# A change to a kernel

A Trainium2 kernel in Tile for eight cores. Each change is traced through the code before it is run; then its result is given, and at the end why.

## The reference

~~~python
import numpy as np
import jax
import jax.numpy as jnp
def _softmax(x, axis=-1):
    return jax.nn.softmax(x, axis=axis)
def _gelu(x):
    return jax.nn.gelu(x, approximate=True)
def _silu(x):
    return jax.nn.silu(x)
def _sigmoid(x):
    return jax.nn.sigmoid(x)
def _layernorm(x, axis=-1, eps=1e-5):
    m = jnp.mean(x, axis=axis, keepdims=True)
    v = jnp.var(x, axis=axis, keepdims=True)
    return (x - m) / jnp.sqrt(v + eps)
def _scatter_add(tgt, idx, src, axis=0):
    return tgt.at[idx].add(src)
def _segment_sum(src, seg, n):
    return jax.ops.segment_sum(src, seg, n)
kernel_name = 'mk_adj_ffn_d1_adj_512_6ccd2b'
def setup_float32(seed: int = 0):
    np.random.seed(seed)
    _w = jnp.asarray
    def _rec_inputs():
        import jax
        import jax.numpy as jnp
        _gk = jax.random.key(0)
        x = -0.0002928 + 1 * jax.random.normal(jax.random.fold_in(_gk, 1), (3327, 512), jnp.float32)
        _a = jax.random.bernoulli(jax.random.fold_in(_gk, 2), 0.00480914, (3327, 3327))
        _a = jnp.logical_or(_a, jnp.swapaxes(_a, -1, -2))
        _a = jnp.logical_or(_a, jnp.eye(3327, dtype=bool))
        _af = _a.astype(jnp.float32)
        _af = _af * jax.random.uniform(jax.random.fold_in(_gk, 3), (3327, 3327), jnp.float32, 0.05, 1)
        adj = _af
        return x, adj
    x, adj = _rec_inputs()
    def _L0_gnn_setup():
        import jax, jax.numpy as jnp
        import numpy as np
        N = 8192
        IN_C = 512
        OUT_C = 512
        key = jax.random.key(0)
        k1, k2, k3 = jax.random.split(key, 3)
        x = jax.random.normal(k1, (N, IN_C), dtype=jnp.float32)
        adj = jax.random.uniform(k2, (N, N), dtype=jnp.float32)
        w = jax.random.uniform(k3, (IN_C, OUT_C), dtype=jnp.float32)
        return {'x': x, 'adj': adj, 'w': w}
    _L0_gnn_all = _L0_gnn_setup()
    _L0_gnn_in = {k: v for k, v in _L0_gnn_all.items() if k in ('w', )}
    del _L0_gnn_all
    def _L0_ffn_setup():
        import jax, jax.numpy as jnp
        import numpy as np
        E = 8
        TOP_K = 2
        D = 512
        H = 1024
        B, S = (16, 4096)
        key = jax.random.key(0)
        ks = jax.random.split(key, 10)
        sd = lambda fan_in: 1.0 / np.sqrt(fan_in)
        x = jax.random.normal(ks[0], (B, S, D), dtype=jnp.float32)
        gw1 = jax.random.uniform(ks[1], (D, D // 2), jnp.float32, -sd(D), sd(D))
        gb1 = jnp.zeros((D // 2,), jnp.float32)
        gw2 = jax.random.uniform(ks[2], (D // 2, E), jnp.float32, -sd(D // 2), sd(D // 2))
        gb2 = jnp.zeros((E,), jnp.float32)
        we1 = jax.random.uniform(ks[3], (E, D, H), jnp.float32, -sd(D), sd(D))
        be1 = jnp.zeros((E, H), jnp.float32)
        we2 = jax.random.uniform(ks[4], (E, H, D), jnp.float32, -sd(H), sd(H))
        be2 = jnp.zeros((E, D), jnp.float32)
        return {'x': x, 'gw1': gw1, 'gb1': gb1, 'gw2': gw2, 'gb2': gb2, 'we1': we1, 'be1': be1, 'we2': we2, 'be2': be2}
    _L0_ffn_all = _L0_ffn_setup()
    _L0_ffn_in = {k: v for k, v in _L0_ffn_all.items() if k in ('gw1', 'gb1', 'gw2', 'gb2', 'we1', 'be1', 'we2', 'be2', )}
    del _L0_ffn_all
    return {
        "x": x,
        "adj": adj,
        "L0_gnn_w": _L0_gnn_in["w"],
        "L0_ffn_gw1": _L0_ffn_in["gw1"],
        "L0_ffn_gb1": _L0_ffn_in["gb1"],
        "L0_ffn_gw2": _L0_ffn_in["gw2"],
        "L0_ffn_gb2": _L0_ffn_in["gb2"],
        "L0_ffn_we1": _L0_ffn_in["we1"],
        "L0_ffn_be1": _L0_ffn_in["be1"],
        "L0_ffn_we2": _L0_ffn_in["we2"],
        "L0_ffn_be2": _L0_ffn_in["be2"],
    }
def reference_float32(x, adj, L0_gnn_w, L0_ffn_gw1, L0_ffn_gb1, L0_ffn_gw2, L0_ffn_gb2, L0_ffn_we1, L0_ffn_be1, L0_ffn_we2, L0_ffn_be2):
    import jax
    import jax.numpy as jnp
    def _L0_gnn_ref(x, adj, w):
        import jax, jax.numpy as jnp
        import numpy as np
        N = 8192
        IN_C = 512
        OUT_C = 512
        A = adj + jnp.eye(adj.shape[0], dtype=adj.dtype)
        deg = jnp.sum(A, axis=1)
        d_inv_sqrt = jax.lax.rsqrt(deg)
        A_hat = A * d_inv_sqrt[:, None] * d_inv_sqrt[None, :]
        mm_1 = A_hat @ x
        return jax.nn.elu(mm_1 @ w)
    def _L0_ffn_ref(x, gw1, gb1, gw2, gb2, we1, be1, we2, be2):
        import jax, jax.numpy as jnp
        import numpy as np
        E = 8
        TOP_K = 2
        D = 512
        H = 1024
        B, S = (16, 4096)
        b, s, d = x.shape
        xf = x.reshape(-1, d)
        T = xf.shape[0]
        gate_logits = jax.nn.relu(xf @ gw1 + gb1) @ gw2 + gb2
        gate_weights = jax.nn.softmax(gate_logits, axis=-1)
        top_w, top_idx = jax.lax.top_k(gate_weights, TOP_K)
        top_w = jax.nn.softmax(top_w, axis=-1)
        combine = jnp.zeros((T, E), dtype=xf.dtype)
        combine = combine.at[jnp.arange(T)[:, None], top_idx].add(top_w)
        out = jnp.zeros_like(xf)
        for e in range(E):
            h = jax.nn.gelu(xf @ we1[e] + be1[e], approximate=False)
            y = h @ we2[e] + be2[e]
            out = out + combine[:, e:e + 1] * y
        return out.reshape(b, s, d)
    x = x + _L0_gnn_ref(_layernorm(x, axis=-1), adj, L0_gnn_w)
    x = x + _L0_ffn_ref((_layernorm(x, axis=-1))[None], L0_ffn_gw1, L0_ffn_gb1, L0_ffn_gw2, L0_ffn_gb2, L0_ffn_we1, L0_ffn_be1, L0_ffn_we2, L0_ffn_be2)[0]
    return x
_drawn_inputs = setup_float32
def setup_float32(seed=0):
    import zlib
    import numpy as np
    out = dict(_drawn_inputs(seed))
    spreads = {'L0_ffn_gb1': (0.0, 0.1),
     'L0_ffn_gb2': (0.0, 0.1),
     'L0_ffn_be1': (0.0, 0.468),
     'L0_ffn_be2': (0.0, 0.1)}
    factors = {}
    for name, (base, spread) in spreads.items():
        noise = np.random.default_rng([zlib.crc32(name.encode()), seed]).standard_normal(out[name].shape)
        drawn = base * np.exp(spread * noise) if base else spread * noise
        out[name] = jnp.asarray(drawn.astype(out[name].dtype))
    for name, factor in factors.items():
        out[name] = (out[name] * factor).astype(out[name].dtype)
    return out
def setup_inputs():
    return {k: jnp.asarray(v).astype(jnp.bfloat16) for k, v in setup_float32(0).items()}
def reference(**inputs):
    out = reference_float32(**{k: v.astype(jnp.float32) for k, v in inputs.items()})
    return jax.tree.map(lambda v: v.astype(jnp.bfloat16), out)
~~~

## The kernel

This version passes the check below. Parts that the changes do not touch are left out, as marked.

~~~python
import concourse.bass as bass
import concourse.tile as tile
from concourse import mybir
from concourse.libnrt import PhysicalAddress, get_dma_mask_from_physical, logical_to_physical_core_id
BF = mybir.dt.bfloat16
F32 = mybir.dt.float32
U32 = mybir.dt.uint32
I32 = mybir.dt.int32
AF = mybir.ActivationFunctionType
OP = mybir.AluOpType
AX = mybir.AxisListType
ET = mybir.EngineType
N = 3327
D = 512
T = 416
P4 = 104
NC26 = 26
E = 8
H = 1024
NS = 208
NMIN = 56
WARM0 = 0
G8 = [list(range(8))]
ORDER = list(range(8))
def input_shard_spec():
    return {}
def kernel(tc, ins, outs):
# ... lines 28 to 36 left out
    with ExitStack() as st:
        st.enter_context(tc.manual_schedule(engines={ET.SP, ET.PE, ET.DVE, ET.Activation, ET.Pool}))
        cst = st.enter_context(tc.sbuf_pool(name="cst", bufs=1))
        wpool = st.enter_context(tc.sbuf_pool(name="wpool", bufs=1))
        pk = st.enter_context(tc.sbuf_pool(name="pk", bufs=1))
        psp = st.enter_context(tc.psum_pool(name="psp", bufs=1))
        PS = psp.tile([128, 8, 512], F32, name="PS")
        def B(b, p, n):
            return PS[0:p, b, 0:n]
        def Bh(b, p, n):
            return PS[0:p, b, :].bitcast(BF)[:, 0:n]
        W01 = wpool.tile([128, 2, 8192], BF, name="W01")
        We = {0: W01[:, 0, :], 1: W01[:, 1, :]}
        for e in range(2, 8):
            We[e] = wpool.tile([128, 8192], BF, name=f"We{e}")[:]
        W1 = {e: We[e][:, 0:4096].rearrange("p (c n) -> p c n", c=4) for e in range(E)}
        W2 = {e: We[e][:, 4096:8192].rearrange("p (c n) -> p c n", c=8) for e in range(E)}
        A = [We[4 + k // 2][0:P4, (k % 2) * 4096:(k % 2) * 4096 + N + 1] for k in range(4)]
        def xt(c, p0=0, p1=128):
            return We[6 + c // 13][p0:p1, (c % 13) * 512:(c % 13) * 512 + 512]
        ph = ExitStack()
        pa = ph.enter_context(tc.sbuf_pool(name="pa", bufs=1))
        tmp = ph.enter_context(tc.sbuf_pool(name="tmp", bufs=2))
        nc.scalar.preload_act_table_set("natural_log_exp_and_others")
        adjv = adj[bass.ds(base, T), :].rearrange("(p k) c -> p k c", k=4)
        xo = pk.tile([P4, 4, D], BF, name="xo")
# ... lines 63 to 69 left out
        brow = pa.tile([66, 128], BF, name="brow")
# ... lines 71 to 75 left out
        ones = cst.tile([128, 128], BF, name="ones")
        nc.vector.memset(ones[:], 1.0)
        ident = cst.tile([128, 128], BF, name="ident")
        nc.gpsimd.affine_select(out=ident[:], in_=ones[:], pattern=[[-1, 128]], base=0,
                                channel_multiplier=1, compare_op=OP.is_equal, fill=0.0)
        one1 = cst.tile([128, 1], F32, name="one1")
        nc.vector.memset(one1[:], 1.0)
        eps1 = cst.tile([128, 1], F32, name="eps1")
        nc.vector.memset(eps1[:], 1e-5)
        nhalf = cst.tile([128, 1], F32, name="nhalf")
        nc.gpsimd.memset(nhalf[:], -0.5)
        zw = cst.tile([128, 512], BF, name="zw")
# ... lines 88 to 90 left out
        hks = pk.tile([128, 4, 4 * NS + P4], BF, name="hks")
        nc.vector.memset(hks[:, :, 4 * NS:4 * NS + P4], 0.0)
        onef = pa.tile([P4, 128], F32, name="onef")
        nc.vector.memset(onef[:], 1.0)
        nc.scalar.dma_start(out=We[7][127:128, 0:12 * 512], in_=xl[:, 13 * 512:25 * 512])
        def loadx(c0, c1):
            w0 = (c0 % 13) * 512
            nc.sync.dma_start(out=We[6 + c0 // 13][0:127, w0:w0 + (c1 - c0) * 512], in_=xv[:, c0 * 512:c1 * 512])
# ... lines 99 to 101 left out
        g2 = pa.tile([128, 2, 8], BF, name="g2")
        nc.scalar.dma_start(out=g2[:], in_=gw2[:, :].rearrange("(c p) n -> p c n", p=128))
        b2row = pa.tile([1, 8], BF, name="b2row")
        nc.scalar.dma_start(out=b2row[:], in_=gb2[:].rearrange("(o n) -> o n", o=1))
        be2s = pk.tile([8, D], BF, name="be2s")
        nc.scalar.dma_start(out=be2s[:], in_=be2[:, :])
        wg = pa.tile([128, 4, D], BF, name="wg")
        g1 = pa.tile([128, 4, 256], BF, name="g1")
        sel = cst.tile([128, 2], F32, name="sel")
        nc.gpsimd.iota(sel[:], pattern=[[1, 2]], base=0, channel_multiplier=0, allow_small_or_imprecise_dtypes=True)
        tt = cst.tile([P4, 4], F32, name="tt")
        nc.gpsimd.iota(tt[:], pattern=[[1, 4]], base=0, channel_multiplier=4, allow_small_or_imprecise_dtypes=True)
        i17 = cst.tile([P4, 17], F32, name="i17")
        nc.gpsimd.iota(i17[:], pattern=[[26, 17]], base=0, channel_multiplier=0, allow_small_or_imprecise_dtypes=True)
        i26 = cst.tile([P4, 26], F32, name="i26")
        nc.gpsimd.iota(i26[:], pattern=[[1, 26]], base=0, channel_multiplier=0, allow_small_or_imprecise_dtypes=True)
        iota8 = cst.tile([P4, 8], F32, name="iota8")
        nc.gpsimd.iota(iota8[:], pattern=[[1, 8]], base=0, channel_multiplier=0, allow_small_or_imprecise_dtypes=True)
        tri = cst.tile([128, 128], BF, name="tri")
        nc.gpsimd.affine_select(out=tri[:], in_=ones[:], pattern=[[1, 128]], base=0,
                                channel_multiplier=-1, compare_op=OP.is_gt, fill=0.0)
        iotas = cst.tile([128, NS], BF, name="iotas")
        nc.gpsimd.iota(iotas[:], pattern=[[1, NS]], base=0, channel_multiplier=0,
                       allow_small_or_imprecise_dtypes=True)
        shv = cst.tile([128, 1], F32, name="shv")
        nc.vector.tensor_copy(shv[:], sel[:, bass.ds(sh, 1)])
        nc.vector.tensor_scalar(out=tt[:], in0=tt[:], scalar1=shv[0:P4, 0:1], scalar2=None, op0=OP.subtract)
        ge = cst.tile([P4, 4, 17], F32, name="ge")
        Lq = cst.tile([P4, 4, 16], F32, name="Lq")
        qv = cst.tile([P4, 4], F32, name="qv")
        Rc = cst.tile([P4, 4, 26], F32, name="Rc")
# ... lines 133 to 139 left out
        mv = pa.tile([P4, 2, 2], F32, name="mv")
        vr = pa.tile([P4, 4], F32, name="vr")
        nm = pa.tile([P4, 4], F32, name="nm")
        rv = pa.tile([P4, 4], F32, name="rv")
        for k in range(2):
            bs = pa.tile([P4, 6], F32, name=f"bs{k}")
# ... lines 146 to 152 left out
        Rr = pa.tile([P4, 4, 26, 2], F32, name="Rr")
        def rstd():
            nc.vector.tensor_scalar(out=nm[:, 0:2], in0=mv[:, :, 0], scalar1=-1.0, scalar2=None, op0=OP.mult)
            nc.scalar.activation(out=rv[:, 0:2], in_=mv[:, :, 1], func=AF.Ln, bias=eps1[0:P4, :])
            nc.scalar.activation(out=rv[:, 2:4], in_=vr[:, 2:4], func=AF.Ln, bias=eps1[0:P4, :], scale=1.0 / D)
            nc.scalar.activation(out=rv[:], in_=rv[:], func=AF.Exp, scale=-0.5)
        def relay():
            nc.vector.tensor_tensor(out=nm[:], in0=nm[:], in1=rv[:], op=OP.mult)
            for t, v in ((0, rv), (1, nm)):
                nc.vector.tensor_tensor(out=Rr[:, :, :, t], in0=Rc[:],
                                        in1=v[:].rearrange("p (k o) -> p k o", o=1).broadcast_to([P4, 4, 26]), op=OP.mult)
        ATr = pk.tile([128, 10816], BF, name="ATr")
        AT = [ATr[:, h * 5408:(h + 1) * 5408].rearrange("p (c k t) -> p c k t", c=NC26, k=2) for h in range(2)]
        GR = [(k, c0, c1) for k in range(4) for (c0, c1) in ((0, 9), (9, 18), (18, 26))]
        degp = pa.tile([P4, 5], F32, name="degp")
        dv = pk.tile([P4, 4], F32, name="dv")
        so = pa.tile([P4, 4, 2], F32, name="so")
        loc = pa.tile([16, 52], F32, name="loc")
        stj = pa.tile([128, NC26, 2], F32, name="stj")
        dg = tmp.tile([P4, 4, P4], F32, name="dg", tag="ex")
        drow = pa.tile([128, 4, P4], F32, name="drow")
        bT = pk.tile([128, 66], F32, name="bT")
        def ptv(i):
            k, c0, c1 = GR[i]
            return Bh((0, 1, 2, 3, 6, 7)[i % 6], 128, (c1 - c0) * P4).rearrange("p (c t) -> p c t", t=P4)
        def trans(i):
            k, c0, c1 = GR[i]
            Av = A[k].rearrange("p (q c) -> p q c", c=26)
            pt = ptv(i)
            for c in range(c0, c1):
                nc.tensor.transpose(pt[:, c - c0, :], Av[:, :, c], ident[0:P4, 0:P4])
        def evac(i, eng):
            k, c0, c1 = GR[i]
            o = AT[k // 2][:, c0:c1, k % 2, :]
            if eng == "v":
                nc.vector.tensor_copy(o, ptv(i))
            else:
                nc.scalar.copy(o, ptv(i))
        def rowsum(k, a, b, col):
            nc.vector.tensor_scalar(out=We[2][0:P4, a:b], in0=A[k][:, a:b], scalar1=1.0, scalar2=None, op0=OP.mult,
                                    op1=OP.add, accum_out=degp[:, col:col + 1])
        def warm(n, b):
            for _ in range(n):
                nc.tensor.matmul(B(b, 128, 512), lhsT=zero, rhs=zw[:], start=True, stop=True)
        def dsend():
            nc.vector.tensor_tensor(out=degp[:, 3:4], in0=degp[:, 3:4], in1=degp[:, 4:5], op=OP.add)
            nc.scalar.activation(out=dv[:], in_=degp[:, 0:4], func=AF.Ln, bias=one1[0:P4, :])
            nc.scalar.activation(out=dv[:], in_=dv[:], func=AF.Exp, scale=-0.5)
            nc.vector.tensor_tensor(out=Rr[:], in0=Rr[:],
                                    in1=dv[:].rearrange("p (k a b) -> p k a b", a=1, b=1).broadcast_to([P4, 4, 26, 2]),
                                    op=OP.mult)
            pq = B(5, 16, 52)
            for k in range(4):
                nc.tensor.matmul(pq, lhsT=Lq[:, k, :], rhs=Rr[:, k].rearrange("p a b -> p (a b)"),
                                 start=(k == 0), stop=(k == 3))
            nc.vector.tensor_copy(loc[:], pq)
        rowsum(0, 0, N + 1, 0)
        for i in range(3):
            trans(i)
            evac(i, "s")
        rowsum(1, 0, N + 1, 1)
        rstd()
        for i in range(3, 6):
            trans(i)
            evac(i, "s")
        rowsum(2, 0, N + 1, 2)
        relay()
        for i in range(6, 8):
            trans(i)
            evac(i, "s")
        trans(8)
        rowsum(3, 0, 1664, 3)
        rowsum(3, 1664, N + 1, 4)
        trans(9)
        trans(10)
        dsend()
        trans(11)
        evac(8, "v")
        nc.vector.memset(xt(13, 0, 1)[:, 0:2], 0.0)
        loadx(13, 17)
        loadx(17, 22)
        loadx(22, 26)
        nc.sync.dma_start(out=wg[:], in_=gw[:, :].rearrange("(c p) n -> p c n", p=128))
        nc.sync.dma_start(out=g1[:], in_=gw1[:, :].rearrange("(c p) n -> p c n", p=128))
        evac(9, "s")
        evac(10, "v")
        evac(11, "s")
        pb = Bh(4, 128, 66)
        nc.tensor.transpose(pb, brow[:], ident[0:66, 0:66])
        nc.scalar.copy(bT[:], pb)
        nc.vector.tensor_tensor(out=so[:, :, 0], in0=dv[:], in1=rv[:], op=OP.mult)
        nc.vector.tensor_tensor(out=so[:, :, 1], in0=dv[:], in1=nm[:], op=OP.mult)
        for k in range(4):
            nc.vector.tensor_scalar(out=dg[:, k, :], in0=ident[0:P4, 0:P4], scalar1=dv[:, k:k + 1], scalar2=None,
                                    op0=OP.mult)
        warm(WARM0, 4)
        stf = stj[:].rearrange("p a b -> p (a b)")
        with tc.collective(replica_groups=G8, shared_outs=[stf], sems=1) as cc:
            (recv,) = cc.sems
            inc = cc.remote_dma_broadcast_einops(stf, loc[:], remote_sem=recv, repeat="R q f -> S (R q) f")
            cc.wait_inc(recv, inc, acquire=[stf])
        def loadw(e):
            nc.sync.dma_start(out=W1[e], in_=we1[e, :, :].rearrange("(c p) n -> p c n", p=128))
            nc.sync.dma_start(out=W2[e], in_=we2[e, :, :].rearrange("(c p) n -> p c n", p=128))
        for e in range(6):
            loadw(e)
        xso = [We[6 + k // 3][0:P4, 6656 + (k % 3) * 512:6656 + (k % 3) * 512 + 512] for k in range(4)]
        for k in range(4):
            nc.gpsimd.tensor_scalar(out=xso[k], in0=xo[:, k, :], scalar1=so[:, k, 0:1],
                                    scalar2=so[:, k, 1:2], op0=OP.mult, op1=OP.add)
        for c in range(NC26):
            if c % 4 == 3:
                nc.scalar.activation(out=xt(c), in_=xt(c), func=AF.Identity,
                                     bias=stj[:, c, 1:2], scale=stj[:, c, 0:1])
            else:
                nc.vector.tensor_scalar(out=xt(c), in0=xt(c), scalar1=stj[:, c, 0:1],
                                        scalar2=stj[:, c, 1:2], op0=OP.mult, op1=OP.add)
        x1 = pk.tile([P4, 4, D], F32, name="x1")
        CT = pk.tile([P4, 4, 2, P4], BF, name="CT")
        Ck = pk.tile([P4, 4, NS], BF, name="Ck")
        C2 = pk.tile([P4, NS], BF, name="C2")
        cbf = pk.tile([P4, 4, 8], BF, name="cbf")
        wv = pk.tile([P4, 2, 4], F32, name="wv")
        s12 = pk.tile([P4, 2, 4], F32, name="s12")
        rows = [pk.tile([1, 32], I32, name=f"row{h}") for h in range(2)]
        mT = pa.tile([128, 4, T], BF, name="mT")
        hk = pa.tile([P4, 4, D], BF, name="hk")
        hT = pa.tile([128, 4, 4, P4], BF, name="hT")
        mx = pa.tile([P4, 4, 8], F32, name="mx")
        mi = pa.tile([P4, 4, 8], U32, name="mi")
        mif = pa.tile([P4, 4, 2], F32, name="mif")
        m1 = pa.tile([P4, 4, 8], BF, name="m1")
        gt = pa.tile([P4, 4, 8], BF, name="gt")
        cats = [pa.tile([P4, 4, 8], BF, name=f"cat{h}") for h in range(2)]
        MMo = pa.tile([P4, 2, 8], BF, name="MMo")
        sl = pa.tile([P4, 8], F32, name="sl")
        Gk = pa.tile([P4, 4, NS], BF, name="Gk")
        gT1 = pa.tile([128, 4, 2, P4], BF, name="gT1")
        bs2 = pa.tile([P4, 4, 6], F32, name="bs2")
        mvk = pa.tile([P4, 4, 2], F32, name="mvk")
        r2 = pa.tile([P4, 4], F32, name="r2")
        exs = {}
        def MM(k):
            return cats[k // 2][:, 3, :] if k % 2 == 0 else MMo[:, k // 2, :]
        def mTe(k):
            h = k // 2
            b = 4 - 4 * h
            nc.vector.tensor_tensor(out=mT[:, :, k * P4:(k + 1) * P4], in0=PS[:, b:b + 4, (k % 2) * P4:(k % 2 + 1) * P4],
                                    in1=drow[:, k:k + 1, :].broadcast_to([128, 4, P4]), op=OP.mult)
        def mmx(k):
            for dc in range(4):
                nc.tensor.matmul(B(4 + k % 2, P4, D), lhsT=mT[:, dc, k * P4:(k + 1) * P4], rhs=wg[:, dc, :],
                                 start=(dc == 0), stop=(dc == 3))
        def exA(k):
            exs[k] = tmp.tile([P4, D], F32, name="ex")
            nc.scalar.activation(out=exs[k][:], in_=B(4 + k % 2, P4, D), func=AF.Exp)
        def elV(k):
            nc.vector.scalar_tensor_tensor(out=x1[:, k, :], in0=B(4 + k % 2, P4, D), scalar=0.0, in1=xo[:, k, :],
                                           op0=OP.max, op1=OP.add)
            nc.vector.scalar_tensor_tensor(out=x1[:, k, :], in0=exs[k][:], scalar=1.0, in1=x1[:, k, :],
                                           op0=OP.min, op1=OP.add)
            nc.vector.bn_stats(out=bs2[:, k, :], in_=x1[:, k, :])
            nc.vector.bn_aggr(out=mvk[:, k, :], in_=bs2[:, k, :])
        def rsA(k):
            nc.scalar.activation(out=r2[:, k:k + 1], in_=mvk[:, k, 1:2], func=AF.Ln, bias=eps1[0:P4, :])
            nc.scalar.activation(out=r2[:, k:k + 1], in_=r2[:, k:k + 1], func=AF.Exp, scale=-0.5)
        def rsP(k):
            nc.vector.tensor_scalar(out=r2[:, k:k + 1], in0=mvk[:, k, 1:2], scalar1=1e-5, scalar2=None, op0=OP.add)
            nc.gpsimd.tensor_tensor(out=r2[:, k:k + 1], in0=r2[:, k:k + 1], in1=nhalf[0:P4, :], op=OP.pow)
        def hV(k):
            nc.vector.tensor_scalar(out=hk[:, k, :], in0=x1[:, k, :], scalar1=mvk[:, k, 0:1], scalar2=r2[:, k:k + 1],
                                    op0=OP.subtract, op1=OP.mult)
        def trh(k):
            pt = Bh(6 + k % 2, 128, 4 * P4).rearrange("p (c t) -> p c t", c=4)
            for dc in range(4):
                nc.tensor.transpose(pt[:, dc, :], hk[:, k, dc * 128:(dc + 1) * 128], ident[0:P4, 0:P4])
            nc.scalar.copy(hT[:, k], pt)
        def gate(k):
            pg = B(4 + k % 2, 128, 2 * P4).rearrange("p (c t) -> p c t", c=2)
            for hc in range(2):
                for dc in range(4):
                    nc.tensor.matmul(pg[:, hc, :], lhsT=g1[:, dc, hc * 128:(hc + 1) * 128], rhs=hT[:, k, dc, :],
                                     start=(dc == 0), stop=(dc == 3))
            nc.scalar.activation(out=gT1[:, k, 0, :], in_=pg[:, 0, :], func=AF.Relu, bias=bT[:, 64:65])
            nc.vector.tensor_scalar(out=gT1[:, k, 1, :], in0=pg[:, 1, :], scalar1=bT[:, 65:66], scalar2=0.0,
                                    op0=OP.add, op1=OP.max)
        def logit(k):
            lg = B(6 + k % 2, P4, 8)
            for hc in range(2):
                nc.tensor.matmul(lg, lhsT=gT1[:, k, hc, :], rhs=g2[:, hc, :], start=(hc == 0), stop=False)
            nc.tensor.matmul(lg, lhsT=ones[0:1, 0:P4], rhs=b2row[:], start=False, stop=True)
            nc.vector.max(out=mx[:, k, :], in_=lg)
            nc.vector.max_index(out=mi[:, k, :], in_max=mx[:, k, :], in_values=lg)
            nc.vector.tensor_copy(mif[:, k, :], mi[:, k, 0:2])
            i1, i2 = mif[:, k, 0:1], mif[:, k, 1:2]
            nc.vector.tensor_scalar(out=m1[:, k, :], in0=iota8[:], scalar1=i1, scalar2=None, op0=OP.is_equal)
            nc.vector.tensor_scalar(out=gt[:, k, :], in0=iota8[:], scalar1=i1, scalar2=None, op0=OP.is_gt)
            nc.vector.scalar_tensor_tensor(out=MM(k), in0=iota8[:], scalar=i2, in1=m1[:, k, :],
                                           op0=OP.is_equal, op1=OP.add)
            nc.vector.scalar_tensor_tensor(out=cats[k // 2][:, 1 + k % 2, :], in0=iota8[:], scalar=i2, in1=gt[:, k, :],
                                           op0=OP.is_gt, op1=OP.add)
            if k % 2:
                nc.vector.tensor_tensor(out=cats[k // 2][:, 0, :], in0=cats[k // 2][:, 3, :], in1=MM(k), op=OP.add)
        def rowT(h):
            prow = B(6, 1, 40)[:, 8:40]
            nc.tensor.matmul(prow, lhsT=ones[0:P4, 0:1], rhs=cats[h][:].rearrange("p a b -> p (a b)"),
                             start=True, stop=True)
            nc.vector.tensor_scalar(out=rows[h][:, 0:8], in0=prow[:, 0:8], scalar1=float(NMIN), scalar2=None, op0=OP.max)
            nc.vector.tensor_copy(rows[h][:, 8:32], prow[:, 8:32])
        def slots(k):
            slot = B(6 + k % 2, P4, 8)
            nc.tensor.matmul(slot, lhsT=tri[0:P4, 0:P4], rhs=MM(k), start=True, stop=False)
            nc.tensor.matmul(slot, lhsT=ones[0:P4, 0:P4], rhs=cats[k // 2][:, 1 + k % 2, :], start=False, stop=True)
            for j in range(2):
                nc.vector.scalar_tensor_tensor(out=sl[:], in0=iota8[:], scalar=mif[:, k, j:j + 1], in1=slot,
                                               op0=OP.is_equal, op1=OP.mult, accum_out=s12[:, j, k:k + 1])
            nc.vector.tensor_scalar(out=Gk[:, k, :], in0=iotas[0:P4, :], scalar1=s12[:, 0, k:k + 1],
                                    scalar2=None, op0=OP.is_equal)
            nc.vector.scalar_tensor_tensor(out=Gk[:, k, :], in0=iotas[0:P4, :], scalar=s12[:, 1, k:k + 1],
                                           in1=Gk[:, k, :], op0=OP.is_equal, op1=OP.add)
        def sortk(k):
            for g in range(2):
                pgk = B((4 if k % 2 == 0 else 6) + g, 128, 2 * NS).rearrange("p (c t) -> p c t", c=2)
                for i in range(2):
                    dc = 2 * g + i
                    nc.tensor.matmul(pgk[:, i, :], lhsT=hk[:, k, dc * 128:(dc + 1) * 128], rhs=Gk[:, k, :],
                                     start=True, stop=True)
                if g == 0:
                    nc.scalar.copy(hks[:, 0:2, k * NS:(k + 1) * NS], pgk)
                else:
                    nc.vector.tensor_copy(hks[:, 2:4, k * NS:(k + 1) * NS], pgk)
        why = "two k groups of 104 tokens, 208 slots each"
        regs = {}
        def ldregs(h):
            def ld(eng, a, b, mx_):
                return nc.values_load_multi_w_load_instructions(rows[h][:, a:b], engines=[eng], min_val=0, max_val=mx_,
                                                                skip_runtime_bounds_check_because=why)[1]
            regs[ET.PE, h] = ld(ET.PE, 0, 8, NS)
            regs[ET.Activation, h] = ld(ET.Activation, 0, 8, NS)
            for e0 in (0, 4):
                nc.tensor.move_shape([nc.tensor.shape_register(h * 8 + e) for e in range(e0, e0 + 4)],
                                     [[(1, regs[ET.PE, h][e])] for e in range(e0, e0 + 4)])
                nc.scalar.move_shape([nc.scalar.shape_register(h * 8 + e) for e in range(e0, e0 + 4)],
                                     [[(1, regs[ET.Activation, h][e])] for e in range(e0, e0 + 4)])
            for eng in (ET.Pool, ET.DVE):
                v = ld(eng, 8, 32, NS)
                for e in range(E):
                    for k in (0, 1):
                        regs[eng, "off", 2 * h + k, e] = 0 if e == 0 else v[8 * k + e]
                    regs[eng, "pos", 2 * h, e] = 0
                    regs[eng, "pos", 2 * h + 1, e] = nc.s_assert_within(v[16 + e], 0, P4,
                                                                        skip_runtime_bounds_check_because=why)
        def seg(eng, what, k, e):
            v = regs[eng, what, k, e]
            return slice(0, P4) if isinstance(v, int) else bass.ds(v, P4)
        hTe = [ATr[:, i * 832:(i + 1) * 832].rearrange("p (c t) -> p c t", c=4) for i in range(3)]
        gTb = [ATr[:, o:o + 1664].rearrange("p (c t) -> p c t", c=8) for o in (2496, 5408)]
        yk = [ATr[:, o:o + 1248].rearrange("p (c t) -> p c t", c=4) for o in (4160, 7072, 8320, 9568)]
        UNITS = [(0, 0), (0, 1), (0, 2), (1, 0), (1, 1), (1, 2), (0, 3), (1, 3), (0, 4), (1, 4), (0, 5), (1, 5),
                 (0, 6), (0, 7), (1, 6), (1, 7)]
        pfn = [0]
        def pyv(u):
            b = 2 if (u < 3 or u % 2) else 6
            return PS[:, b:b + 2, 0:2 * NS].rearrange("p b (c t) -> p b c t", c=2)
        def gather(u):
            h, e = UNITS[u]
            for k in (2 * h, 2 * h + 1):
                nc.gpsimd.tensor_copy(hTe[u % 3][:, :, seg(ET.Pool, "pos", k, e)],
                                      hks[:, :, k * NS:k * NS + NS + P4][:, :, seg(ET.Pool, "off", k, e)])
        def F(u, a=0, b=8):
            h, e = UNITS[u]
            te, se = nc.tensor.shape_register(h * 8 + e), nc.scalar.shape_register(h * 8 + e)
            for hc in range(a, b):
                i = pfn[0] % 4
                pfn[0] += 1
                pf = PS[:, i // 2, (i % 2) * NS:(i % 2 + 1) * NS]
                for dc in range(4):
                    nc.tensor.matmul(pf.shape_from_register(te), lhsT=W1[e][:, dc, hc * 128:(hc + 1) * 128],
                                     rhs=hTe[u % 3][:, dc, :].shape_from_register(te),
                                     start=(dc == 0), stop=(dc == 3))
                nc.scalar.activation(out=gTb[u % 2][:, hc, :].shape_from_register(se),
                                     in_=pf.shape_from_register(se),
                                     func=AF.Gelu, bias=bT[:, e * 8 + hc:e * 8 + hc + 1])
        def S(u, a=0, b=4):
            h, e = UNITS[u]
            te = nc.tensor.shape_register(h * 8 + e)
            py = pyv(u)
            for dc in range(a, b):
                for hc in range(8):
                    nc.tensor.matmul(py[:, dc // 2, dc % 2, :].shape_from_register(te),
                                     lhsT=W2[e][:, hc, dc * 128:(dc + 1) * 128],
                                     rhs=gTb[u % 2][:, hc, :].shape_from_register(te),
                                     start=(hc == 0), stop=(hc == 7))
            if b == 4:
                for k in (2 * h, 2 * h + 1):
                    nc.vector.tensor_copy(yk[k].rearrange("p (b c) t -> p b c t", c=2)[:, :, :, seg(ET.DVE, "off", k, e)],
                                          py[:, :, :, seg(ET.DVE, "pos", k, e)])
        def pyzero(u):
            for dc in range(4):
                nc.tensor.matmul(pyv(u)[:, dc // 2, dc % 2, :], lhsT=zero, rhs=zw[:, 0:NS], start=True, stop=True)
        for h in range(2):
            b0 = 4 - 4 * h
            hooks = {}
            if h == 0:
                def dro():
                    pdr = B(0, 128, 4 * P4)
                    nc.tensor.matmul(pdr, lhsT=onef[:], rhs=dg[:].rearrange("p a b -> p (a b)"), start=True, stop=True)
                    nc.scalar.copy(drow[:].rearrange("p a b -> p (a b)"), pdr)
                hooks = {10: dro}
            else:
                mTe(0)
                mTe(1)
                hooks = {2: lambda: (mmx(0), exA(0), elV(0), rsA(0)),
                         4: lambda: (mmx(1), exA(1), hV(0), elV(1), rsA(1)),
                         10: lambda: (trh(0), hV(1)), 12: lambda: gate(0), 14: lambda: logit(0), 15: lambda: trh(1),
                         16: lambda: (slots(0), gate(1)), 18: lambda: (logit(1), sortk(0)), 20: lambda: rowT(0),
                         21: lambda: slots(1), 24: lambda: sortk(1)}
            for c in range(NC26):
                for dc in range(4):
                    nc.tensor.matmul(PS[:, b0 + dc, 0:NS], lhsT=xt(c)[:, dc * 128:(dc + 1) * 128],
                                     rhs=AT[h][:, c].rearrange("p a b -> p (a b)"),
                                     start=(c == 0), stop=(c == NC26 - 1))
                if c == NC26 - 2:
                    for dc in range(4):
                        for k in range(2):
                            nc.tensor.matmul(PS[:, b0 + dc, k * P4:(k + 1) * P4],
                                             lhsT=xso[2 * h + k][:, dc * 128:(dc + 1) * 128],
                                             rhs=ident[0:P4, 0:P4], start=False, stop=False,
                                             skip_group_check=True)
                if c in hooks:
                    hooks[c]()
        loadw(6)
        loadw(7)
        mTe(2)
        mTe(3)
        ldregs(0)
        gather(0)
        gather(1)
        mmx(2)
        exA(2)
        elV(2)
        rsP(2)
        mmx(3)
        exA(3)
        nc.scalar.preload_act_table(AF.Gelu)
        pyzero(0)
        F(0, 0, 4)
        elV_split = nc.vector.scalar_tensor_tensor(out=x1[:, 3, :], in0=B(5, P4, D), scalar=0.0, in1=xo[:, 3, :],
                                                   op0=OP.max, op1=OP.add)
        hV(2)
        nc.vector.scalar_tensor_tensor(out=x1[:, 3, :], in0=exs[3][:], scalar=1.0, in1=x1[:, 3, :],
                                       op0=OP.min, op1=OP.add)
# ... lines 505 to 532 left out
        th = pa.tile([P4, 4, 8], F32, name="th")
        ex8 = pa.tile([P4, 4, 8], F32, name="ex8")
        ssum = pa.tile([P4, 4], F32, name="ssum")
        dp = pa.tile([P4, 4], F32, name="dp")
        cm = pa.tile([P4, 8], F32, name="cm")
        def weights():
            nc.vector.tensor_tensor(out=ex8[:], in0=mx[:], in1=mx[:, :, 0:1].broadcast_to([P4, 4, 8]), op=OP.subtract)
            nc.scalar.activation(out=th[:], in_=ex8[:], func=AF.Tanh, scale=0.5)
            nc.vector.tensor_scalar(out=ex8[:], in0=th[:], scalar1=-1.0, scalar2=1.0, op0=OP.mult, op1=OP.add)
            nc.vector.reciprocal(out=ex8[:], in_=ex8[:])
            nc.vector.scalar_tensor_tensor(out=ex8[:], in0=th[:], scalar=1.0, in1=ex8[:], op0=OP.add, op1=OP.mult)
            nc.vector.tensor_reduce(out=ssum[:], in_=ex8[:], axis=AX.X, op=OP.add)
            nc.vector.reciprocal(out=ssum[:], in_=ssum[:])
            nc.vector.scalar_tensor_tensor(out=dp[:], in0=ex8[:, :, 1], scalar=-1.0, in1=ssum[:], op0=OP.add, op1=OP.mult)
            nc.scalar.activation(out=dp[:], in_=dp[:], func=AF.Tanh, scale=-0.5)
            nc.vector.tensor_scalar(out=wv[:, 0, :], in0=dp[:], scalar1=0.5, scalar2=0.5, op0=OP.mult, op1=OP.add)
            nc.vector.tensor_scalar(out=wv[:, 1, :], in0=dp[:], scalar1=-0.5, scalar2=0.5, op0=OP.mult, op1=OP.add)
        def cbuild(k):
            nc.vector.tensor_scalar(out=Ck[:, k, :], in0=iotas[0:P4, :], scalar1=s12[:, 0, k:k + 1],
                                    scalar2=wv[:, 0, k:k + 1], op0=OP.is_equal, op1=OP.mult)
            nc.vector.tensor_scalar(out=C2[:], in0=iotas[0:P4, :], scalar1=s12[:, 1, k:k + 1],
                                    scalar2=wv[:, 1, k:k + 1], op0=OP.is_equal, op1=OP.mult)
            nc.vector.tensor_tensor(out=Ck[:, k, :], in0=Ck[:, k, :], in1=C2[:], op=OP.add)
            nc.vector.tensor_scalar(out=cm[:], in0=iota8[:], scalar1=mif[:, k, 0:1], scalar2=wv[:, 0, k:k + 1],
                                    op0=OP.is_equal, op1=OP.mult)
            nc.vector.tensor_scalar(out=cbf[:, k, :], in0=iota8[:], scalar1=mif[:, k, 1:2], scalar2=wv[:, 1, k:k + 1],
                                    op0=OP.is_equal, op1=OP.mult)
            nc.vector.tensor_tensor(out=cbf[:, k, :], in0=cbf[:, k, :], in1=cm[:], op=OP.add)
        weights()
        for k in range(4):
            cbuild(k)
        ph.close()
        pcs = st.enter_context(tc.sbuf_pool(name="pcs", bufs=2))
        pc1 = st.enter_context(tc.sbuf_pool(name="pc1", bufs=1))
        cT = pc1.tile([8, 4, P4], BF, name="cT")
        ob = pc1.tile([P4, 4, D], BF, name="ob")
        def consts():
            pct = Bh(4, P4, 8 * P4).rearrange("p (k s t) -> p k s t", k=4, s=2)
            for k in range(4):
                for s in range(2):
                    nc.tensor.transpose(pct[:, k, s, :], Ck[:, k, s * P4:(s + 1) * P4], ident[0:P4, 0:P4])
            nc.scalar.copy(CT[:], pct)
            pc = Bh(5, 8, 4 * P4).rearrange("p (k t) -> p k t", k=4)
            for k in range(4):
                nc.tensor.transpose(pc[:, k, :], cbf[:, k, :], ident[0:P4, 0:P4])
            nc.scalar.copy(cT[:], pc)
        def addb(k):
            pe = B(4 + k % 2, P4, D)
            nc.tensor.matmul(pe, lhsT=cT[:, k, :], rhs=be2s[:], start=True, stop=True)
            nc.vector.scalar_tensor_tensor(out=x1[:, k, :], in0=pe, scalar=-1.0, in1=x1[:, k, :],
                                           op0=OP.add, op1=OP.add)
        yrs = {}
        def back(k):
            pt2 = Bh(4 + k % 2, P4, 2 * D).rearrange("p (s d) -> p s d", s=2)
            yrs[k] = pcs.tile([P4, 2, D], BF, name="yr")
            for s in range(2):
                for dc in range(4):
                    nc.tensor.transpose(pt2[:, s, dc * 128:(dc + 1) * 128], yk[k][:, dc, s * P4:(s + 1) * P4], ident[:])
            nc.scalar.copy(yrs[k][:, 0, :], pt2[:, 0, :])
            nc.vector.tensor_copy(yrs[k][:, 1, :], pt2[:, 1, :])
        def comb(k, b):
            po = B(b, P4, D)
            for s in range(2):
                nc.tensor.matmul(po, lhsT=CT[:, k, s, :], rhs=yrs[k][:, s, :], start=(s == 0), stop=(s == 1))
            nc.vector.tensor_tensor(out=ob[:, k, :], in0=po, in1=x1[:, k, :], op=OP.add)
        extra = {4: lambda: consts(), 5: lambda: (addb(0), addb(1)), 6: lambda: (addb(2), addb(3))}
        for u in range(3, 16):
            if u + 2 < 16:
                gather(u + 2)
            F(u)
            S(u - 1)
            if u in extra:
                extra[u]()
            if u == 14:
                back(0)
                back(1)
                gather_done = True
            if u == 15:
                comb(0, 4)
                comb(1, 5)
        S(15)
        back(2)
        back(3)
        comb(2, 4)
        comb(3, 5)
        land = W01[0:P4, :, :].rearrange("p a b -> p (a b)")
        with tc.collective(replica_groups=G8, shared_outs=[W01[:]], sems=4) as cc:
            for arm in tc.SwitchCoreId([ET.Pool], n=256):
                if arm.logical % 8 == 0:
                    cc.wait_entry_barrier(synchronizes=[W01[:]])
# ... lines 623 to 644 left out
~~~

## The check

Each version is built for the chip and then run in the instruction-level simulator with its race detector on. The run must end, and the outputs must be finite and agree with the reference within bounds. A version can fail by a data race, a semaphore race, a deadlock, NaN or inf, wrong values, a read of memory that it has not written, or a refusal by the build. The simulator fills memory that was never written with NaN and refuses most reads of bytes that still belong to an earlier tile. Tile gives a tile its slot at its first write; tiles of one tag take their slots in the order in which the code first writes them, while other ready work may be reordered; a deadlock over slots is found when the kernel is built. The race detector takes semaphore waits and drains, with what follows from them, as order. Queue order serves between TensorE's matmuls and transposes, except in the row-tile case below; on another engine it does not order a compute instruction's write after an earlier compute instruction's read, whatever the distance. It also counts as data races, when nothing orders them, two engines on one PSUM bank and 32-partition quadrant, reads included; two matmuls from different row tiles of one tiling mode into one bank and quadrant; and two Pool instructions in which different Q7 cores both read or both write the same 16 partitions, the cores being counted from each operand's start partition. A wait on an engine's compute instruction covers its earlier compute instructions. Most reads of SBUF or PSUM bytes last written under another tensor's name are refused, padding included.

## Change 1, to the kernel above

~~~diff
--- before.py
+++ after.py
@@ -40,11 +40,13 @@
         wpool = st.enter_context(tc.sbuf_pool(name="wpool", bufs=1))
         pk = st.enter_context(tc.sbuf_pool(name="pk", bufs=1))
         psp = st.enter_context(tc.psum_pool(name="psp", bufs=1))
-        PS = psp.tile([128, 8, 512], F32, name="PS")
+        pf = [psp.tile([128, 512], F32, name=f"pf{i}") for i in range(4)]
+        pyt = [psp.tile([128, 2, 512], F32, name=f"py{i}") for i in range(2)]
+        BK = [pf[0][:], pf[1][:], pyt[0][:, 0, :], pyt[0][:, 1, :], pf[2][:], pf[3][:], pyt[1][:, 0, :], pyt[1][:, 1, :]]
         def B(b, p, n):
-            return PS[0:p, b, 0:n]
+            return BK[b][0:p, 0:n]
         def Bh(b, p, n):
-            return PS[0:p, b, :].bitcast(BF)[:, 0:n]
+            return BK[b][0:p, :].bitcast(BF)[:, 0:n]
         W01 = wpool.tile([128, 2, 8192], BF, name="W01")
         We = {0: W01[:, 0, :], 1: W01[:, 1, :]}
         for e in range(2, 8):
@@ -161,8 +163,9 @@
             for t, v in ((0, rv), (1, nm)):
                 nc.vector.tensor_tensor(out=Rr[:, :, :, t], in0=Rc[:],
                                         in1=v[:].rearrange("p (k o) -> p k o", o=1).broadcast_to([P4, 4, 26]), op=OP.mult)
-        ATr = pk.tile([128, 10816], BF, name="ATr")
-        AT = [ATr[:, h * 5408:(h + 1) * 5408].rearrange("p (c k t) -> p c k t", c=NC26, k=2) for h in range(2)]
+        atc = ExitStack()
+        atp = atc.enter_context(tc.sbuf_pool(name="atp", bufs=1, side="right"))
+        AT = [atp.tile([128, NC26, 2, P4], BF, name=f"AT{h}")[:] for h in range(2)]
         GR = [(k, c0, c1) for k in range(4) for (c0, c1) in ((0, 9), (9, 18), (18, 26))]
         degp = pa.tile([P4, 5], F32, name="degp")
         dv = pk.tile([P4, 4], F32, name="dv")
@@ -174,7 +177,7 @@
         bT = pk.tile([128, 66], F32, name="bT")
         def ptv(i):
             k, c0, c1 = GR[i]
-            return Bh((0, 1, 2, 3, 6, 7)[i % 6], 128, (c1 - c0) * P4).rearrange("p (c t) -> p c t", t=P4)
+            return Bh((0, 1, 2, 3, 6, 7, 0, 1, 2, 3, 0, 1)[i], 128, (c1 - c0) * P4).rearrange("p (c t) -> p c t", t=P4)
         def trans(i):
             k, c0, c1 = GR[i]
             Av = A[k].rearrange("p (q c) -> p q c", c=26)
@@ -217,31 +220,26 @@
             evac(i, "s")
         rowsum(2, 0, N + 1, 2)
         relay()
-        for i in range(6, 8):
+        for i in range(6, 10):
             trans(i)
-            evac(i, "s")
-        trans(8)
         rowsum(3, 0, 1664, 3)
         rowsum(3, 1664, N + 1, 4)
-        trans(9)
-        trans(10)
         dsend()
-        trans(11)
-        evac(8, "v")
+        evac(6, "v")
         nc.vector.memset(xt(13, 0, 1)[:, 0:2], 0.0)
         loadx(13, 17)
         loadx(17, 22)
         loadx(22, 26)
         nc.sync.dma_start(out=wg[:], in_=gw[:, :].rearrange("(c p) n -> p c n", p=128))
         nc.sync.dma_start(out=g1[:], in_=gw1[:, :].rearrange("(c p) n -> p c n", p=128))
-        evac(9, "s")
-        evac(10, "v")
-        evac(11, "s")
         pb = Bh(4, 128, 66)
         nc.tensor.transpose(pb, brow[:], ident[0:66, 0:66])
         nc.scalar.copy(bT[:], pb)
         nc.vector.tensor_tensor(out=so[:, :, 0], in0=dv[:], in1=rv[:], op=OP.mult)
         nc.vector.tensor_tensor(out=so[:, :, 1], in0=dv[:], in1=nm[:], op=OP.mult)
+        evac(7, "s")
+        evac(8, "s")
+        evac(9, "s")
         for k in range(4):
             nc.vector.tensor_scalar(out=dg[:, k, :], in0=ident[0:P4, 0:P4], scalar1=dv[:, k:k + 1], scalar2=None,
                                     op0=OP.mult)
@@ -296,9 +294,10 @@
             return cats[k // 2][:, 3, :] if k % 2 == 0 else MMo[:, k // 2, :]
         def mTe(k):
             h = k // 2
-            b = 4 - 4 * h
-            nc.vector.tensor_tensor(out=mT[:, :, k * P4:(k + 1) * P4], in0=PS[:, b:b + 4, (k % 2) * P4:(k % 2 + 1) * P4],
-                                    in1=drow[:, k:k + 1, :].broadcast_to([128, 4, P4]), op=OP.mult)
+            for dc in range(4):
+                nc.vector.tensor_tensor(out=mT[:, dc, k * P4:(k + 1) * P4],
+                                        in0=BK[4 - 4 * h + dc][:, (k % 2) * P4:(k % 2 + 1) * P4],
+                                        in1=drow[:, k, :], op=OP.mult)
         def mmx(k):
             for dc in range(4):
                 nc.tensor.matmul(B(4 + k % 2, P4, D), lhsT=mT[:, dc, k * P4:(k + 1) * P4], rhs=wg[:, dc, :],
@@ -405,15 +404,14 @@
         def seg(eng, what, k, e):
             v = regs[eng, what, k, e]
             return slice(0, P4) if isinstance(v, int) else bass.ds(v, P4)
-        hTe = [ATr[:, i * 832:(i + 1) * 832].rearrange("p (c t) -> p c t", c=4) for i in range(3)]
-        gTb = [ATr[:, o:o + 1664].rearrange("p (c t) -> p c t", c=8) for o in (2496, 5408)]
-        yk = [ATr[:, o:o + 1248].rearrange("p (c t) -> p c t", c=4) for o in (4160, 7072, 8320, 9568)]
         UNITS = [(0, 0), (0, 1), (0, 2), (1, 0), (1, 1), (1, 2), (0, 3), (1, 3), (0, 4), (1, 4), (0, 5), (1, 5),
                  (0, 6), (0, 7), (1, 6), (1, 7)]
         pfn = [0]
+        def nb(u):
+            pfn[0] += 1
+            return BK[(0, 1)[pfn[0] % 2] if u < 3 else (0, 1, 4, 5)[pfn[0] % 4]]
         def pyv(u):
-            b = 2 if (u < 3 or u % 2) else 6
-            return PS[:, b:b + 2, 0:2 * NS].rearrange("p b (c t) -> p b c t", c=2)
+            return pyt[0 if (u < 3 or u % 2) else 1][:, :, 0:2 * NS].rearrange("p b (c t) -> p b c t", c=2)
         def gather(u):
             h, e = UNITS[u]
             for k in (2 * h, 2 * h + 1):
@@ -423,9 +421,7 @@
             h, e = UNITS[u]
             te, se = nc.tensor.shape_register(h * 8 + e), nc.scalar.shape_register(h * 8 + e)
             for hc in range(a, b):
-                i = pfn[0] % 4
-                pfn[0] += 1
-                pf = PS[:, i // 2, (i % 2) * NS:(i % 2 + 1) * NS]
+                pf = nb(u)[:, 0:NS]
                 for dc in range(4):
                     nc.tensor.matmul(pf.shape_from_register(te), lhsT=W1[e][:, dc, hc * 128:(hc + 1) * 128],
                                      rhs=hTe[u % 3][:, dc, :].shape_from_register(te),
@@ -445,7 +441,7 @@
                                      start=(hc == 0), stop=(hc == 7))
             if b == 4:
                 for k in (2 * h, 2 * h + 1):
-                    nc.vector.tensor_copy(yk[k].rearrange("p (b c) t -> p b c t", c=2)[:, :, :, seg(ET.DVE, "off", k, e)],
+                    nc.vector.tensor_copy(yk[k][:].rearrange("p (b c) t -> p b c t", c=2)[:, :, :, seg(ET.DVE, "off", k, e)],
                                           py[:, :, :, seg(ET.DVE, "pos", k, e)])
         def pyzero(u):
             for dc in range(4):
@@ -458,41 +454,47 @@
                     pdr = B(0, 128, 4 * P4)
                     nc.tensor.matmul(pdr, lhsT=onef[:], rhs=dg[:].rearrange("p a b -> p (a b)"), start=True, stop=True)
                     nc.scalar.copy(drow[:].rearrange("p a b -> p (a b)"), pdr)
-                hooks = {10: dro}
+                hooks = {3: lambda: (trans(10), trans(11), evac(10, "s"), evac(11, "s")), 10: dro}
             else:
                 mTe(0)
                 mTe(1)
                 hooks = {2: lambda: (mmx(0), exA(0), elV(0), rsA(0)),
-                         4: lambda: (mmx(1), exA(1), hV(0), elV(1), rsA(1)),
-                         10: lambda: (trh(0), hV(1)), 12: lambda: gate(0), 14: lambda: logit(0), 15: lambda: trh(1),
-                         16: lambda: (slots(0), gate(1)), 18: lambda: (logit(1), sortk(0)), 20: lambda: rowT(0),
-                         21: lambda: slots(1), 24: lambda: sortk(1)}
+                         4: lambda: (mmx(1), exA(1), hV(0), elV(1)),
+                         11: lambda: (trh(0), rsA(1), hV(1)), 13: lambda: gate(0), 15: lambda: (logit(0), trh(1)),
+                         17: lambda: (gate(1), slots(0)), 20: lambda: (logit(1), sortk(0)), 23: lambda: rowT(0),
+                         24: lambda: slots(1)}
             for c in range(NC26):
                 for dc in range(4):
-                    nc.tensor.matmul(PS[:, b0 + dc, 0:NS], lhsT=xt(c)[:, dc * 128:(dc + 1) * 128],
+                    nc.tensor.matmul(BK[b0 + dc][:, 0:NS], lhsT=xt(c)[:, dc * 128:(dc + 1) * 128],
                                      rhs=AT[h][:, c].rearrange("p a b -> p (a b)"),
                                      start=(c == 0), stop=(c == NC26 - 1))
                 if c == NC26 - 2:
                     for dc in range(4):
                         for k in range(2):
-                            nc.tensor.matmul(PS[:, b0 + dc, k * P4:(k + 1) * P4],
+                            nc.tensor.matmul(BK[b0 + dc][:, k * P4:(k + 1) * P4],
                                              lhsT=xso[2 * h + k][:, dc * 128:(dc + 1) * 128],
                                              rhs=ident[0:P4, 0:P4], start=False, stop=False,
                                              skip_group_check=True)
                 if c in hooks:
                     hooks[c]()
+        atc.close()
+        mp_ = st.enter_context(tc.sbuf_pool(name="moe", bufs=1, side="right", reuse_waits="tile"))
+        hTe = [mp_.tile([128, 4, NS], BF, name=f"hTe{i}") for i in range(3)]
+        gTb = [mp_.tile([128, 8, NS], BF, name=f"gTb{i}") for i in range(2)]
+        yk = [mp_.tile([128, 4, NS + P4], BF, name=f"yk{i}") for i in range(4)]
         loadw(6)
         loadw(7)
         mTe(2)
         mTe(3)
         ldregs(0)
-        gather(0)
-        gather(1)
         mmx(2)
         exA(2)
         elV(2)
         rsP(2)
         mmx(3)
+        sortk(1)
+        gather(0)
+        gather(1)
         exA(3)
         nc.scalar.preload_act_table(AF.Gelu)
         pyzero(0)
@@ -558,44 +560,40 @@
             nc.vector.tensor_scalar(out=cbf[:, k, :], in0=iota8[:], scalar1=mif[:, k, 1:2], scalar2=wv[:, 1, k:k + 1],
                                     op0=OP.is_equal, op1=OP.mult)
             nc.vector.tensor_tensor(out=cbf[:, k, :], in0=cbf[:, k, :], in1=cm[:], op=OP.add)
-        weights()
-        for k in range(4):
-            cbuild(k)
-        ph.close()
-        pcs = st.enter_context(tc.sbuf_pool(name="pcs", bufs=2))
-        pc1 = st.enter_context(tc.sbuf_pool(name="pc1", bufs=1))
-        cT = pc1.tile([8, 4, P4], BF, name="cT")
-        ob = pc1.tile([P4, 4, D], BF, name="ob")
+        cT = pk.tile([8, 4, P4], BF, name="cT")
+        def nbh(p, n):
+            return nb(5)[0:p, :].bitcast(BF)[:, 0:n]
         def consts():
-            pct = Bh(4, P4, 8 * P4).rearrange("p (k s t) -> p k s t", k=4, s=2)
+            pct = nbh(P4, 8 * P4).rearrange("p (k s t) -> p k s t", k=4, s=2)
             for k in range(4):
                 for s in range(2):
                     nc.tensor.transpose(pct[:, k, s, :], Ck[:, k, s * P4:(s + 1) * P4], ident[0:P4, 0:P4])
             nc.scalar.copy(CT[:], pct)
-            pc = Bh(5, 8, 4 * P4).rearrange("p (k t) -> p k t", k=4)
+            pc = nbh(8, 4 * P4).rearrange("p (k t) -> p k t", k=4)
             for k in range(4):
                 nc.tensor.transpose(pc[:, k, :], cbf[:, k, :], ident[0:P4, 0:P4])
             nc.scalar.copy(cT[:], pc)
         def addb(k):
-            pe = B(4 + k % 2, P4, D)
+            pe = nb(5)[0:P4, :]
             nc.tensor.matmul(pe, lhsT=cT[:, k, :], rhs=be2s[:], start=True, stop=True)
             nc.vector.scalar_tensor_tensor(out=x1[:, k, :], in0=pe, scalar=-1.0, in1=x1[:, k, :],
                                            op0=OP.add, op1=OP.add)
         yrs = {}
         def back(k):
-            pt2 = Bh(4 + k % 2, P4, 2 * D).rearrange("p (s d) -> p s d", s=2)
+            pt2 = nbh(P4, 2 * D).rearrange("p (s d) -> p s d", s=2)
             yrs[k] = pcs.tile([P4, 2, D], BF, name="yr")
             for s in range(2):
                 for dc in range(4):
                     nc.tensor.transpose(pt2[:, s, dc * 128:(dc + 1) * 128], yk[k][:, dc, s * P4:(s + 1) * P4], ident[:])
             nc.scalar.copy(yrs[k][:, 0, :], pt2[:, 0, :])
             nc.vector.tensor_copy(yrs[k][:, 1, :], pt2[:, 1, :])
-        def comb(k, b):
-            po = B(b, P4, D)
+        def comb(k):
+            po = nb(5)[0:P4, :]
             for s in range(2):
                 nc.tensor.matmul(po, lhsT=CT[:, k, s, :], rhs=yrs[k][:, s, :], start=(s == 0), stop=(s == 1))
             nc.vector.tensor_tensor(out=ob[:, k, :], in0=po, in1=x1[:, k, :], op=OP.add)
-        extra = {4: lambda: consts(), 5: lambda: (addb(0), addb(1)), 6: lambda: (addb(2), addb(3))}
+        extra = {3: weights, 4: lambda: cbuild(0), 5: lambda: cbuild(1), 6: lambda: cbuild(2), 7: lambda: cbuild(3),
+                 8: consts, 9: lambda: (addb(0), addb(1)), 10: lambda: (addb(2), addb(3))}
         for u in range(3, 16):
             if u + 2 < 16:
                 gather(u + 2)
@@ -603,18 +601,22 @@
             S(u - 1)
             if u in extra:
                 extra[u]()
+            if u == 7:
+                ph.close()
+                pcs = st.enter_context(tc.sbuf_pool(name="pcs", bufs=2))
+                pc1 = st.enter_context(tc.sbuf_pool(name="pc1", bufs=1))
+                ob = pc1.tile([P4, 4, D], BF, name="ob")
             if u == 14:
                 back(0)
                 back(1)
-                gather_done = True
             if u == 15:
-                comb(0, 4)
-                comb(1, 5)
+                comb(0)
+                comb(1)
         S(15)
         back(2)
         back(3)
-        comb(2, 4)
-        comb(3, 5)
+        comb(2)
+        comb(3)
         land = W01[0:P4, :, :].rearrange("p a b -> p (a b)")
         with tc.collective(replica_groups=G8, shared_outs=[W01[:]], sems=4) as cc:
             for arm in tc.SwitchCoreId([ET.Pool], n=256):
~~~

### Trace

**Step 1. Hunks in order.**
- `PS` (8 banks, one tile) becomes `pf[0..3]` and `pyt[0..1]`. `BK` maps bank 0..7 to pf0, pf1, py0a, py0b, pf2, pf3, py1a, py1b.
- `ATr` leaves `pk`; `AT` becomes two tiles in pool `atp`, right side.
- `ptv` banks become (0,1,2,3,6,7,0,1,2,3,0,1).
- `trans(6..9)` run in one block; `evac(6)` to `evac(9)` move later; `trans(10)`, `trans(11)` and their evacuations leave the prologue.
- `mTe` is split into four ops, one per bank.
- `hTe`, `gTb`, `yk` leave `ATr`; `nb(u)` chooses the F banks.
- Hooks: h=0 gains `3: (trans(10), trans(11), evac(10), evac(11))`; h=1 is re-spaced and `sortk(1)` moves after `mmx(3)`.
- `atc.close()`, then pool `moe` with `reuse_waits="tile"`; the gathers follow `sortk(1)`.
- The tail: `cT` goes to `pk`, scratch banks come from `nb(5)`, weights and cbuild become extras, and `ph.close()` moves to u=7.

**Step 2. PSUM space.** Four tiles of one bank plus two of two banks make 8 banks, all of the 16 KiB per partition. That closes exactly.

**Step 3. Early transposes and banks.** `trans(0..5)` use banks 0,1,2,3,6,7 and are evacuated in the loops. `trans(6..9)` use 0..3 after `evac(0..3)`. `pq` takes bank 5 and `pb` bank 4. `evac(6,"v")` reads bank 0 and `evac(7..9,"s")` read 1..3. At the hook, `trans(10)` takes bank 0 and `trans(11)` bank 1, both evacuated by then in code order, while the h=0 accumulation sits in banks 4..7. `dro` at c=10 takes bank 0 after `evac(10)`. The banks hold up.

**Step 4. What do the moved transposes read?** `GR` has three groups per k, so i=10 is (3, 9, 18) and i=11 is (3, 18, 26). Both read `A[3]`. With k=3, `A[3] = We[5][0:104, 4096:4096+3328]`. In the old code both transposes stood before the collective. Now they are issued inside the h=0 loop at c=3.

Between the old place and the new one stands the untouched `for e in range(6): loadw(e)`. For e=5 its second DMA writes `W2[5] = We[5][:, 4096:8192]`, covering 128 partitions and columns 4096..8191. This contains all of `A[3]`.

**Step 5. Can the load be held behind the transposes?** Tile derives dependences from the order in which the code is traced. `loadw(5)` comes first, so the DMA waits for the earlier readers (`trans(9)`, the two `rowsum(3, ...)`), and `trans(10)` becomes a read after that write. It waits for the DMA and then reads weights. No printed line reloads the adjacency into `We[5]`, and the bytes carry the same tile name, so neither a race nor a refused read arises. The stale-order question therefore ends in wrong data: `AT[1][:, 9:26, 1, :]` holds transposed `we2[5]` values.

**Step 6. How large is the effect?** Half h=1 uses `AT[1]` as `rhs` for all 26 c. For k=3, 17 of the 26 column groups are replaced, so 104 of the 416 tokens on each core lose about two thirds of their neighbours and gain dense values of up to 1/32 over about 2176 columns. The degree came from `rowsum(3, ...)` before the overwrite and stays right, so no guard corrects the sum. The values stay finite. `mm_1 @ w` with w in [0,1] over 512 channels spreads the error into `x1` and the routing.

**Step 7. Do the other `A` reads precede the loads?** `trans(6..8)` read `A[2]` and `trans(9)` reads `A[3]`; all stand before `loadw`. Only i=10 and i=11 are affected.

**Step 8. SBUF sum.** The right-side pool `atp` holds 2 × 10816 = 21632 B. `moe` holds 3×1664 + 2×3328 + 4×2496 = 4992 + 6656 + 9984 = 21632 B, the same. `pk` grows by `cT`, 832 B.

The printed tiles, rounded to 32 B, come to about 131072 (W) + 3648 (cst) + 46880 (pk with AT) + 25408 (pa) + 4096 (tmp) = 211104. With `cT` that is 211936, against about 208 KiB = 212992 usable by the Trainium skill's SBUF page. About 1 KiB remains, less tiles in left-out lines, so the exact total cannot be formed. A refusal for space stays possible, unproved.

**Step 9. Fresh tiles in `moe`.** Is `hTe` written before F reads it? The first gather writes columns 0..103 and the second writes pos..pos+103. The register count is at most pos+104, and the floor of 56 is under 104. `gTb` is written and read with the same count. In `yk`, segments begin at off, each 104 wide; off(7) = 208 − n7 is at least 104, so the last reaches column 208 and `back` reads 0..207. All are covered.

**Step 10. Is `pyt[1]` read beyond what was written?** `sortk(1)` writes 2×208 = 416 columns in banks 6 and 7, so the 104-wide reads there meet written bytes. `pyzero(0)` covers `pyt[0]`. This closes on those writes.

**Step 11. Moved hooks and pools.** `sortk(1)` needs `Gk[:,1]`, written by `slots(1)` at c=24, and the gathers now follow it. `sortk(1)` uses banks 6 and 7 while `mmx(3)` uses 5: disjoint. `ph.close()` follows `cbuild(3)` at u=7; `consts` at u=8 reads `Ck`, `cbf` and `cT`, all in `pk`. `mTe` reads one PSUM input per op, which VectorE allows.

**Step 12. Forecast.** The certain fault is that `trans(10)` and `trans(11)` read `A[3]` after `loadw(5)` has replaced it with expert 5's second weights. It is ordered, written and finite, so it should surface only in the comparison as wrong values. The tight SBUF total is the lesser alternative, and would be met first if real.

Verdict before the run: it gives wrong values (chance of passing: 4 in 100).

### Result

The version gave wrong values.

~~~text
AssertionError: relative error 2.849976e-01 > 2e-2
assert 0.28499763287480523 < 0.02
~~~

## Trying a fix

Steps 4 to 6 found it: `loadw(5)` fills `A[3]` before `trans(10)` and `trans(11)`. The comparison's relative error, 0.28499763287480523 against 2e-2, fits one corrupted quarter of each core's tokens. The repair issues `loadw(5)` after both transposes, which stay in the hook.

~~~diff
--- before.py
+++ after.py
@@ -253,5 +253,5 @@
             nc.sync.dma_start(out=W1[e], in_=we1[e, :, :].rearrange("(c p) n -> p c n", p=128))
             nc.sync.dma_start(out=W2[e], in_=we2[e, :, :].rearrange("(c p) n -> p c n", p=128))
-        for e in range(6):
+        for e in range(5):
             loadw(e)
         xso = [We[6 + k // 3][0:P4, 6656 + (k % 3) * 512:6656 + (k % 3) * 512 + 512] for k in range(4)]
@@ -455,5 +455,5 @@
                     nc.tensor.matmul(pdr, lhsT=onef[:], rhs=dg[:].rearrange("p a b -> p (a b)"), start=True, stop=True)
                     nc.scalar.copy(drow[:].rearrange("p a b -> p (a b)"), pdr)
-                hooks = {3: lambda: (trans(10), trans(11), evac(10, "s"), evac(11, "s")), 10: dro}
+                hooks = {3: lambda: (trans(10), trans(11), evac(10, "s"), evac(11, "s"), loadw(5)), 10: dro}
             else:
                 mTe(0)
~~~

Tile now sees both transposes as earlier readers of `A[3]`, so the load of `W2[5]` waits for them and `AT[1]` receives adjacency. Expert 5 is first used by unit 10, well after the hook, and `loadw(6)` and `loadw(7)` still follow on the same queue. No tile, byte or bank is added. The remaining risk is a second numerical fault hidden by the first one, in the re-spaced hooks or in left-out lines. Chance of passing: 90 in 100.

The patched version passed the check.

The run confirms that issuing `loadw(5)` after the transposes cures the fault; it was not run on a chip. Both transposes stay in the hook, so the change is kept. It gives up the early issue of both loads of expert 5, though only `W2[5]` overlaps `A[3]`; `W1[5]` covers `A[2]`, whose readers already stood earlier. The last-named risk, a second numerical fault, did not appear.

## Why change 1 failed

The deciding rule, that Tile takes dependences from code order, comes from the Tile model and not from the message. Before the change `trans(10)` and `trans(11)` stood ahead of the early loads, so the DMA into their columns had to wait for them. A chip would compute the same wrong values, since semaphores enforce the order; not run.

The trace in hindsight. The forecast was right. Steps 4 and 5 decided it: the overlap of `A[3]` with `W2[5]`, then the read ordered after the write. The counts of step 6 recompute: 17 of 26 groups, 2176 columns, 104 of 416 tokens, bound 1/32.

Step 8: "25408 (pa)" is false; the printed `pa` tiles, rounded to 32 B, sum to 25376, making the total 211904 with `cT`. The subtotal without `cT` becomes 211072; its other sums hold.

The space doubt in steps 8 and 12 rested on left-out lines; the run reached the comparison, so the build had room, and the patched version keeps the same tiles.

Step 11 is false in saying that `consts` reads `cT`: it reads `Ck`, `cbf` and `ident` and writes `CT` and `cT`, and `addb` reads `cT`. Its conclusion stands, since `cT` is in `pk` and `ident` in `cst`, which `ph.close()` does not close. The other bank and pool checks of steps 3 and 9 to 11 agree with the code; of those lines the patched version changes only the hook at c=3, by adding `loadw(5)` after the evacuations.

To carry over. When a read is moved later in a kernel that reuses one buffer for two contents, look for any write to the same bytes, a load or another, between the old place and the new one; Tile will order the read after it, and the read then gets the new contents without a race.
